# A change to a kernel

A Trainium2 kernel in raw Bass. Each change is traced through the code before it is run; then its result is given, and at the end why.

## The kernel

This version passes the check below. Parts that the changes do not touch are left out, as marked.

~~~python
import numpy as np
import concourse.bass as bass
from concourse import mybir
from contextlib import ExitStack, contextmanager
FP32 = mybir.dt.float32
F32R = mybir.dt.float32r
BF16 = mybir.dt.bfloat16
F16 = mybir.dt.float16
I16 = mybir.dt.int16
U32 = mybir.dt.uint32
ALU = mybir.AluOpType
ACT = mybir.ActivationFunctionType
AX = mybir.AxisListType
P = 128
B = 16
D = 512
KT = D // P
C = 4
J = B // C
CW = J * P
E = 8
HU = 256
HT = HU // P
UW = KT * HU + HT * D
# ... lines 25 to 31 left out
GN_EPS = 1e-3
SCALE = float(1.0 / np.sqrt(128.0))
# ... lines 34 to 39 stand in the diff
                  ("in_scale", 4 * KT), ("head_wb", 8), ("b1", 2 * U), ("smooth", Q * 8), ("gamma", KT), ("beta", KT)):
    COLS[_name] = (_n, _n + _w)
# ... lines 42 to 45 left out
def ramp(b):
    return bass.ds(b * P, P)
# ... lines 48 to 52 left out
def cleared_semaphores(nc, names):
    sems = [nc.alloc_semaphore(n) for n in names]
# ... lines 55 to 57 left out
def tile_statistics(nc, env, dve, stats, count, tiles, done=0):
# ... lines 59 to 63 left out
def three_products(nc, out, a_hi, a_lo, b_hi, b_lo, first, last):
    nc.tensor.matmul(out, a_hi, b_hi, start=first, stop=False)
    nc.tensor.matmul(out, a_hi, b_lo, start=False, stop=False)
    return nc.tensor.matmul(out, a_lo, b_hi, start=False, stop=last)
# ... lines 68 to 77 left out
        self.nc, self.env, self.rows, self.lo, self.hi, self.hs = nc, env, rows, lo, hi, hs
        self.lo_rest, self.hi_rest = lo_plain, hi_plain
        self.first, self.count = first, last - first
        self.dram, self.dram_plain = env.dram["w_half"], env.dram["w_plain"]
        (rows_in0, rows_in1, self.summed, self.centred, self.hi_in, self.lo_in, self.hi_st, lo_st0, lo_st1) = sems
# ... lines 83 to 137 left out
        rows, lo, k = self.rows[n % 2], self.lo, self.where(n)[1]
# ... lines 139 to 149 left out
class LateWeights(ReadyWeights):
    def at(self, i, delay):
        if not isinstance(i, int):
            return None
        n, rest = divmod(i - LATE_FIRST - delay, LATE_EVERY)
        return n if rest == 0 and 0 <= n < self.count else None
# ... lines 156 to 177 left out
    def hi_segs(self, act, n, segs):
# ... lines 179 to 183 left out
        for _, a, b, f in segs:
            self.nc.scalar.activation(self.hi[:, a:b], rows[:, a:b], ACT.Copy,
                                      scale=self.env.wfac[:, f * KT + k:f * KT + k + 1])
    def hi_plain(self, act, n):
        self.nc.scalar.activation(self.hi_rest[:], self.rows[n % 2][:, self.PLAIN:], ACT.Copy).then_inc(self.hi_in, 1)
    def lo_segs(self, dve, n, segs):
        rows, lo, k = self.rows[n % 2], self.lo, self.where(n)[1]
        dve.wait_ge(self.hi_in, n + 1)
        if segs[0] is self.SEGS[0]:
            self.lo_free(dve, n)
        for _, a, b, f in segs:
            self.nc.vector.scalar_tensor_tensor(lo[:, a:b], rows[:, a:b],
                                                self.env.wfac[:, f * KT + k:f * KT + k + 1],
                                                self.hi[:, a:b], ALU.mult, ALU.subtract)
# ... lines 198 to 207 stand in the diff
            return mem.at("a_" + name, kb, shape, dt)
# ... lines 209 to 215 stand in the diff
        self.wg_raw = self.wT[:, :, 0:D]
        self.wo = [at("wo_" + n, 32 + 8 * i, [P, KT, D], F32R) for i, n in enumerate(("hi", "lo"))]
        self.wo_raw = at("wo_raw", 40, [P, KT, D])
        self.wh, self.a_T, self.mask, self.whT = (at(n, 48 + 2 * i, [P, KT, P]) for i, n in enumerate(
            ("wh", "a_T", "mask", "whT")))
        self.cn = at("cn", 56, [P, J, D])
        self.wg = [at("wg_" + n, 64 + 8 * i, [P, KT, D], F32R) for i, n in enumerate(("hi", "lo"))]
        self.hi = [at(f"xT_hi{i}", 80 + 8 * i, [P, KT, CW], F32R) for i in range(2)]
        self.lo = [at(f"xT_lo{i}", 96 + 8 * i, [P, KT, CW], F32R) for i in range(2)]
        self.xn = [at(f"xn{i}", 112 + 8 * i, [P, J, D]) for i in range(2)]
        self.cT = [at(f"cT{i}", 128 + 8 * i, [P, J, KT, P]) for i in range(2)]
        self.pT = at("pT", 144, [P, KT, CW])
        self.m = [at("m_" + n, 152 + 2 * i, [P, KT, P], F32R) for i, n in enumerate(("hi", "lo"))]
# ... lines 229 to 234 stand in the diff
        env, dram = self.env, self.env.dram
# ... lines 236 to 245 left out
        rows(3)
# ... lines 247 to 266 stand in the diff
    def tensor(self, pe):
        nc, env = self.nc, self.env
        bank = env.bank
# ... lines 270 to 276 left out
        def turn(c):
            pe.wait_ge(self.normed, c * J + J)
            pe.wait_ge(self.p_sb, c * KT)
            for k in range(KT):
                for j in range(J):
                    last = nc.tensor.transpose(bank[k][:, ramp(j)], self.xn[c % 2][:, j, ramp(k)], env.ident[:])
                last.then_inc(self.turned, 1)
# ... lines 284 to 288 left out
        def gated(c, fs):
            for f in fs:
                n = c * KT + f
                if n == 0:
                    pe.wait_ge(self.wg_lo, 1)
                if n >= 2:
                    pe.wait_ge(self.w_sb, n - 1)
                for k in range(KT):
# ... lines 297 to 302 stand in the diff
                pe.wait_ge(self.s_add, c)
            pe.wait_ge(self.p_sb, c * KT + KT)
# ... lines 305 to 308 left out
            last.then_inc(self.s_ps, 1)
# ... lines 310 to 325 left out
    def scalar(self, act):
        nc, env = self.nc, self.env
        bank = env.bank
# ... lines 329 to 332 left out
        def high(c):
# ... lines 334 to 339 stand in the diff
        act.wait_ge(self.m_ps, 1)
        nc.scalar.activation(self.m[0][:], bank[7][:].rearrange("p (h n) -> p h n", h=KT), ACT.Copy
                             ).then_inc(self.m_split, 1)
        act.wait_ge(self.wg_in, 16)
        nc.scalar.activation(self.wg[0][:], self.wg_raw, ACT.Copy).then_inc(self.wg_hi, 1)
        high(0)
        roots_of(1)
        for c in range(C):
            for h in range(KT):
                act.wait_ge(self.p_ps, c * KT + h + 1)
                if c:
                    act.wait_ge(self.s_ps, c)
                nc.scalar.activation(self.pT[:, h, :], bank[h][:], ACT.Copy).then_inc(self.p_sb, 1)
            for f in range(KT):
                act.wait_ge(self.w_ps, c * KT + f + 1)
                nc.scalar.activation(self.wT[:, f, c * CW:(c + 1) * CW], bank[5 + f % 2][:], ACT.Relu
# ... lines 356 to 366 stand in the diff
        def statistics(c):
# ... lines 368 to 420 left out
        def half_constants():
# ... lines 422 to 439 left out
            dve.wait_ge(steps, 6)
# ... lines 441 to 446 stand in the diff
        v.tensor_tensor(self.m[1][:], bank[7][:].rearrange("p (h n) -> p h n", h=KT), self.m[0][:].bitcast(FP32),
                        ALU.subtract).then_inc(self.m_split, 1)
# ... lines 449 to 454 left out
        constants()
# ... lines 456 to 468 stand in the diff
        dve.wait_ge(self.s_add, C)
        v.tensor_tensor(m1, s_T, mask, ALU.mult).then_inc(self.chain, 1)
        dve.wait_ge(self.chain, 1)
# ... lines 472 to 477 stand in the diff
    def __init__(self, nc, env, mem, sems, re, so):
        self.nc, self.env, self.re, self.so = nc, env, re, so
        def at(name, kb, shape, dt=FP32):
            return mem.at("v_" + name, kb, shape, dt)
        (self.u_ps, self.u_sb, self.o_ps, self.o_in, self.stat, self.aggr, self.eps_in, self.root, self.recip, self.y_n,
         self.t_ps, self.y_T, self.z_in, self.hi_in, self.lo_in, self.out_ps, self.x_in, self.final) = sems
# ... lines 484 to 526 left out
        nc, env, re, so = self.nc, self.env, self.re, self.so
        bank = env.bank
# ... lines 529 to 585 left out
        nc, env = self.nc, self.env
        bank = env.bank
# ... lines 588 to 624 left out
        nc, env, re, so = self.nc, self.env, self.re, self.so
        bank, v, st, mv = env.bank, nc.vector, self.st, self.mv
# ... lines 627 to 686 left out
def retention(nc, env, mem, so):
    with ExitStack() as ctx:
        sems = ctx.enter_context(cleared_semaphores(nc, ["a_" + n for n in Retention.A] + ["v_" + n for n in Values.A]))
# ... lines 690 to 712 left out
class Route:
    def __init__(self, sb):
        self.gates = sb("t_gates", [P, 2, B])
        self.pos = sb("t_pos", [P, 2, B], U32)
# ... lines 717 to 722 stand in the diff
        self.tok_in, self.word_in, self.b1_in, self.b2_in, self.gT_in = (
            ctx.enter_context(nc.semaphore("r_" + n)) for n in ("tok_in", "word_in", "b1_in", "b2_in", "gT_in"))
class Count:
    def __init__(self):
        self.now = 0
    def one(self):
        self.now += 1
        return 1
class Sorting:
    N = SLOTS_N
    def __init__(self, nc, env, ctx, mem, xT, route, units):
        self.nc, self.env, self.xT, self.route, self.units = nc, env, xT, route, units
        at = [78.0]
        def sb(name, shape, dt=FP32):
            kb = at[0]
            at[0] += -(-int(np.prod(shape[1:])) // 8) * 32 / KB
            return mem.at("r_" + name, kb, shape, dt)
# ... lines 740 to 743 left out
        self.lg, self.top, self.idf, self.posn = (sb(n, [P, B, E]) for n in ("lg", "top", "idf", "posn"))
# ... lines 745 to 747 left out
        self.tri, self.ones, self.cols = (sb(n, [P, P]) for n in ("tri", "ones", "cols"))
# ... lines 749 to 766 left out
        self.same, self.picked = mem.at("r_same", 170, [P, self.N, E]), mem.at("r_picked", 171.25, [P, self.N, E])
        (self.wg_in, self.wg_hi, self.wg_lo, self.normed, self.turned, self.hi_in, self.lo_in,
         self.lps, self.lsb, self.tps, self.lg_in, self.dif_in, self.e1_in, self.made, self.pad_in, self.scan_in, self.sort_ps,
         self.at_in, self.b2_raw_in, self.b2_hi_in, self.g_in, self.gtp, self.steps, self.gate_steps,
         self.ve_in, self.rs_in) = (
             ctx.enter_context(nc.semaphore("r_" + n)) for n in (
# ... lines 773 to 787 left out
        dram = self.env.dram
# ... lines 789 to 821 left out
        env = self.env
# ... lines 823 to 827 left out
    def turn(self, pe, c):
        pe.wait_ge(self.normed, c * J + J)
        for k in range(KT):
            if c:
                pe.wait_ge(self.lo_in, (c - 1) * KT + k + 1)
            for j in range(J):
                last = self.nc.tensor.transpose(self.env.bank[k][:, ramp(j)], self.xn[c][:, j, ramp(k)], self.env.ident[:])
            last.then_inc(self.turned, 1)
# ... lines 836 to 875 left out
        for first in (0, E + 1):
            nc.gpsimd.memset(gpad[:, :, :, first + E:first + E + 1], 1.0).then_inc(self.pad_in, 1)
    def tensor(self, pe, sh):
        nc, env = self.nc, self.env
        bank, ident = env.bank, env.ident
# ... lines 881 to 915 left out
        nc, env = self.nc, self.env
# ... lines 917 to 921 left out
        nc, env = self.nc, self.env
# ... lines 923 to 937 left out
        nc, env = self.nc, self.env
        act.wait_ge(self.gtp, 1)
        nc.scalar.activation(self.route.gT[:], env.bank[7][:], ACT.Copy).then_inc(self.route.gT_in, 1)
    def vector(self, dve, sh):
        nc, env, route, N = self.nc, self.env, self.route, self.N
        v = nc.vector
        bank, cols, oh, eos = env.bank, self.cols, self.oh, self.eos
        n_ = Count()
        steps = self.steps
# ... lines 947 to 994 left out
        end = self.tiles[1][:, 4:]
# ... lines 996 to 1039 left out
        v.tensor_tensor(self.same[:], cols[:, 0:E].unsqueeze(1).broadcast_to([P, N, E]),
                             eos[:, 0:N].unsqueeze(2).broadcast_to([P, N, E]), ALU.is_equal).then_inc(steps, n_.one())
        b1 = env.cols("b1")[:, 0:2 * E].rearrange("p (e i) -> p i e", i=HT)
        for i in range(HT):
            dve.wait_ge(steps, n_.now)
            v.tensor_tensor(self.picked[:], self.same[:], b1[:, i].unsqueeze(1).broadcast_to([P, N, E]), ALU.mult).then_inc(steps, n_.one())
# ... lines 1046 to 1051 stand in the diff
        n_ = Count()
        steps = self.gate_steps
# ... lines 1054 to 1056 left out
        v.tensor_copy(route.pos[:], self.posf[:]).then_inc(steps, n_.one())
        v.tensor_tensor(graw[:, 1, :], self.e1[:], graw[:, 0, :], ALU.mult).then_inc(steps, n_.one())
# ... lines 1059 to 1068 left out
        for first in (0, E + 1):
# ... lines 1070 to 1082 left out
def round_fp8(nc, dve, done, count, y, q):
    half, bits = y.bitcast(F16), y.bitcast(I16)
# ... lines 1085 to 1091 left out
class Memory:
    def __init__(self, nc, base):
        self.nc, self.base = nc, base
    def at(self, name, kb, shape, dt=FP32):
        return self.nc.alloc_sbuf_tensor_at(name, shape, dt, offset=self.base + int(kb * KB))
class UnitWeights:
# ... lines 1098 to 1103 stand in the diff
        self.first_hi = [mem.at(f"f_hi{i}", 160 + 4 * i, [P, KT, HU], F32R) for i in range(2)]
        self.first_lo, self.first_raw = ([mem.at(f"f_{n}{i}", kb, [P, KT, HU], dt) for i, kb in enumerate((153.125, 168))]
                                         for n, dt in (("lo", F32R), ("raw", FP32)))
# ... lines 1107 to 1113 stand in the diff
    def hi_part(self, act, u):
        act.wait_ge((self.raw_in0, self.raw_in1)[u], 16)
        self.nc.scalar.activation(self.hi[u][:], self.raw[u][:], ACT.Copy).then_inc(self.hi_in, 1)
    def lo_part(self, dve, u):
        dve.wait_ge(self.hi_in, u + 1)
        self.nc.vector.tensor_tensor(self.lo[u][:], self.raw[u][:], self.hi[u][:].bitcast(FP32), ALU.subtract
                                     ).then_inc(self.lo_in, 1)
# ... lines 1121 to 1125 left out
class Routed:
    DIGITS = 8
    FIRST_LOW = (2, 3, 6, 7)
# ... lines 1129 to 1142 stand in the diff
        pool.wait_ge(self.route.tok_in, 1)
        for c in range(C):
            pool.wait_ge(self.so.rows_st[c], 16)
        for s in range(SLOTS_N):
            if s >= 2:
                pool.wait_ge(self.turned, s - 1)
            self.nc.gpsimd.indirect_dma_start(
                self.rows[s % 2][:], None, self.env.dram["x_rows"],
                bass.IndirectOffsetOnAxis(ap=self.route.tok[:, s:s + 1], axis=0)).then_inc(self.rows_in[s % 2], 16)
# ... lines 1152 to 1158 stand in the diff
        last.then_inc(self.turned, 1)
    def base(self, s):
# ... lines 1161 to 1164 left out
                                         skip_runtime_bounds_check_because="three bits of the word")
        self.bases[s] = expert * UW
# ... lines 1167 to 1187 stand in the diff
            pe.wait_ge(self.route.gT_in, 1)
        if s >= 2:
            pe.wait_ge(self.y_in, s - 1)
        for i in range(HT):
            last = self.nc.tensor.matmul(self.env.bank[6 + s % 2][:], self.hT[s % 2][:, i, :],
                                         self.units.experts[:, bass.ds(self.bases[s] + (KT * HU + i * D), D)],
# ... lines 1194 to 1241 stand in the diff
                y_out(s)
            if s >= 0 and s % 4 == 3 and s // 4 < self.ready.count:
                self.ready.hi_part(act, s // 4)
            if s == SLOTS_N - 3:
                act.wait_ge(self.ready.hi_st, self.ready.STORED * self.ready.count)
                self.units.hi_part(act, 0)
        act.wait_ge(self.y_ps, SLOTS_N)
# ... lines 1249 to 1262 stand in the diff
                self.ready.lo_part(dve, s // 4 - 1)
# ... lines 1264 to 1286 left out
class SharedAndQuantised:
    FS = 2 * HT
    def __init__(self, nc, env, ctx, mem, xT, units, hidden, ready, routed, n2, route, so):
        self.nc, self.env, self.xT, self.units, self.hid, self.ready, self.ro, self.route = (
            nc, env, xT, units, hidden, ready, routed, route)
# ... lines 1292 to 1301 left out
        (self.h_ps, self.h_in, self.lo_in, self.y_ps, self.x_in, self.stats, self.chain, self.n2_in, self.normed,
         self.turned, self.copied, self.y_in, self.clamped, self.whole, self.q_in, stored0, stored1) = (
             ctx.enter_context(nc.semaphore("z_" + n)) for n in (
# ... lines 1305 to 1310 left out
    FIRST_BANKS = (4, 5, 2, 6)
# ... lines 1312 to 1324 left out
    def first_gelu(self, act, f):
        nc, env = self.nc, self.env
        act.wait_ge(self.h_ps, self.FS)
        bank, bias = env.bank[self.FIRST_BANKS[f]], env.col("b1", 2 * E + f)
        nc.scalar.activation(self.h0[:, f, :], bank[:], ACT.Gelu, bias=bias)
        nc.scalar.activation(self.h0_hi[:, f, :], bank[:], ACT.Gelu, bias=bias).then_inc(self.h_in, 1)
    def first_low(self, dve, f):
        dve.wait_ge(self.h_in, f + 1)
        self.nc.vector.tensor_tensor(self.h0_lo[:, f, :], self.h0[:, f, :], self.h0_hi[:, f, :].bitcast(FP32),
                                     ALU.subtract).then_inc(self.lo_in, 1)
    def hidden(self, pe, c, fs):
        nc, env = self.nc, self.env
        for f in fs:
            u, i = divmod(f, HT)
# ... lines 1339 to 1345 stand in the diff
                last = three_products(nc, env.bank[f % 2][:], self.w1[u][0][:, k, ramp(i)], self.w1[u][1][:, k, ramp(i)],
                                      self.xT[0][:, ck(c, k)], self.xT[1][:, ck_lo(c, k)], k == 0, k == KT - 1)
            last.then_inc(self.h_ps, 1)
    def outputs(self, pe, c, js=range(J)):
        nc, env = self.nc, self.env
        for j in js:
# ... lines 1352 to 1359 stand in the diff
            nc.tensor.matmul(env.bank[2 + j % 2][:], self.route.gT[32 * c:32 * c + 32, ramp(j)],
                             self.route.b2[32 * c:32 * c + 32, :], start=True, stop=False)
            for f in range(self.FS):
                u, i = divmod(f, HT)
                if j == 0:
                    pe.wait_ge(self.lo_in, c * self.FS + f + 1)
# ... lines 1366 to 1369 left out
    def turn(self, pe, c):
        nc, env = self.nc, self.env
        pe.wait_ge(self.normed, c * J + J)
        for k in range(KT):
            if c:
                pe.wait_ge(self.y_in, (c * KT - KT + k + 1) * 4)
            else:
                pe.wait_ge(self.ro.y_in, SLOTS_N)
            for j in range(J):
                last = nc.tensor.transpose(env.bank[4 + k][:, ramp(j)], self.xn[:, j, ramp(k)], env.ident[:])
            last.then_inc(self.turned, 1)
# ... lines 1381 to 1392 left out
    def gelu(self, act, c, f):
        nc, env = self.nc, self.env
# ... lines 1395 to 1398 left out
        bias = env.col("b1", 2 * E + f)
# ... lines 1400 to 1402 left out
        nc, env = self.nc, self.env
# ... lines 1404 to 1452 left out
        nc, env = self.nc, self.env
        a, half = self.n2[0][:], self.n2[3][:]
# ... lines 1455 to 1473 left out
        nc, env = self.nc, self.env
# ... lines 1475 to 1480 left out
        nc, env = self.nc, self.env
# ... lines 1482 to 1490 left out
        nc, env = self.nc, self.env
# ... lines 1492 to 1497 left out
        nc, env = self.nc, self.env
# ... lines 1499 to 1575 left out
        nc, env = self.nc, self.env
# ... lines 1577 to 1584 left out
class Dense:
    STEPS = 7 + J
    def __init__(self, nc, env, ctx, mem, home, late, wp_in, a_ps, e_in, x_in, mhalf):
        self.nc, self.env, self.late = nc, env, late
        self.wp_in, self.a_ps, self.e_in, self.rows_in, self.mhalf = wp_in, a_ps, e_in, x_in, mhalf
        def at(name, kb, shape, dt=FP32):
            return mem.at("d_" + name, kb, shape, dt)
        kv, kvx, wq, wqx, spare = (SLOTS[h] for h in home)
        self.raw, self.w = {}, {}
        for name, hi, lo, n in (("gate1", 149, 147, P), ("up", spare, spare + 8, D), ("down", 139, 131, D),
                                ("expert", kv, kv + 8, D)):
            self.raw[name] = at("raw_" + name, lo, [P, KT, n])
            self.w[name] = [at(f"{name}_hi", hi, [P, KT, n], F32R), at(f"{name}_lo", lo, [P, KT, n], F32R)]
        self.hi = [at(f"xT_hi{c}", kb, [P, KT, CW], F32R) for c, kb in enumerate((kvx, wq, wqx, 64))]
        self.lo = [at(f"xT_lo{c}", kb, [P, KT, CW], F32R) for c, kb in enumerate((kvx + 8, 122, wqx + 8, 72))]
# ... lines 1600 to 1603 left out
        self.lg, self.top = (at(n, kb, [P, B, 8]) for n, kb in (("lg", 159.5), ("top", 172)))
# ... lines 1605 to 1612 left out
        self.bank = env.bank
# ... lines 1614 to 1635 left out
        last = self.nc.scalar.activation(self.w[name][0][:, a:b, :], self.raw[name][:, a:b, :], ACT.Copy)
# ... lines 1637 to 1641 left out
        hi, lo = self.w[name]
# ... lines 1643 to 1646 left out
        last = self.nc.vector.tensor_tensor(lo[:, a:b, :], self.raw[name][:, a:b, :], hi[:, a:b, :].bitcast(FP32),
                                            ALU.subtract)
# ... lines 1649 to 1659 left out
        nc, env, s = self.nc, self.env, slice(c * J, c * J + J)
# ... lines 1661 to 1665 left out
        env = self.env
# ... lines 1667 to 1675 left out
    def turn(self, pe, c, ks):
        pe.wait_ge(self.normed, c * J + J)
        for k in ks:
            if c * KT + k >= 2:
                pe.wait_ge(self.lo_in, c * KT + k - 1)
            if c == 3 and k == 1:
                pe.wait_ge(self.gates, 1)
            for j in range(J):
                last = self.nc.tensor.transpose(self.bank[2 + k % 2][:, ramp(j)], self.xn[c][:, j, ramp(k)],
                                                self.env.ident[:])
            last.then_inc(self.turned, 1)
# ... lines 1687 to 1743 left out
        v, s, first = self.nc.vector, slice(c * J, c * J + J), self.STEPS * c
# ... lines 1745 to 1757 left out
        v, s, gates, first = self.nc.vector, slice(c * J, c * J + J), self.gates, self.STEPS * c + 2 + J
# ... lines 1759 to 1769 left out
    def up(self, pe, c, f):
        if c == 0 and f == 0:
            pe.wait_ge(self.wlo, self.n["up"])
            pe.wait_ge(self.lo_in, KT)
            pe.wait_ge(self.e_in, 3 * Q * B)
        if c * KT + f >= 2:
            pe.wait_ge(self.hlo, c * KT + f - 1)
        w = self.w["up"]
        for k in range(KT):
            last = three_products(self.nc, self.bank[f % 2][:], w[0][:, k, ramp(f)], w[1][:, k, ramp(f)],
                                  self.hi[c][:, k, :], self.lo[c][:, k, :], k == 0, k == KT - 1)
        last.then_inc(self.h_ps, 1)
# ... lines 1782 to 1909 left out
def attention(nc, env, ctx, mem, ready, late, sh):
    n_ = "t_"
    def sb(name, kb, shape, dt=FP32):
        return mem.at(n_ + name, kb, shape, dt)
    NH = 2 * QH + 2 * QG
    KH = 2 * QH
# ... lines 1916 to 1946 left out
    bank = env.bank
    b3 = [bank[i][:].rearrange("p (h n) -> p h n", n=P) for i in range(8)]
    M = Q * B
    FIRST, LOOPS = 3, 4
# ... lines 1951 to 1961 left out
    def steps(eng, step, end=M - 1):
# ... lines 1963 to 1984 left out
        def context(m):
            if m == 0:
                sp.wait_ge(sh.lo_in, C * sh.FS)
            elif m == 1:
                sp.wait_ge(sh.y_ps, C * J)
            if m:
                sp.wait_ge(clo_in, m)
            sp.dma_start((cr if m else cr0)[:], env.dram["ctxT"][m % B]).then_inc(cr_in, 16)
# ... lines 1993 to 2069 left out
        def context(m):
            pool.wait_ge(cr_in, m * 16 + 16)
            if later(m, 2):
                pool.wait_ge(a_ps, m * 2)
            env.carry(pool)
            nc.gpsimd.tensor_scalar(c_hi[:], cr[:], 1.0, None, ALU.mult).then_inc(chi_in, 1)
            pool.wait_ge(chi_in, m + 1)
            nc.gpsimd.tensor_tensor(c_lo[:], cr[:], c_hi[:].bitcast(FP32), ALU.subtract).then_inc(clo_in, 1)
# ... lines 2078 to 2154 left out
        def turn(m):
            if later(m, 1):
                pe.wait_ge(ex_in, m * 2 - 1)
            else:
                pe.wait_ge(sh.copied, KT)
            for part, (out, heads) in enumerate(((4, range(KH, NH)), (0, range(0, QH)), (1, range(QH, KH)))):
                pe.wait_ge(n_in, m * 4 + part + 2)
                for n, h in enumerate(heads):
                    last = nc.tensor.transpose(b3[out][:, n, :], hn[:, h, :], env.ident[:])
                last.then_inc(t_ps, 1)
# ... lines 2165 to 2547 left out
def sorted_to_attention(nc, env, xT, units, mem, hs, n2, route, so):
    PL = ReadyWeights.PLAIN
    with ExitStack() as ctx:
        ready = ReadyWeights(nc, env, [ctx.enter_context(nc.semaphore("w_" + n)) for n in ReadyWeights.NAMES],
# ... lines 2552 to 2562 left out
        ro = Routed(nc, env, ctx, mem, units, ready, route, so)
# ... lines 2564 to 2596 left out
def build(nc, dram):
    env = Env()
    env.dram = dram
    with ExitStack() as top:
        def sb(ctx, name, shape, dt=FP32):
            return ctx.enter_context(nc.sbuf_tensor(name, shape, dt))
        env.bank = [top.enter_context(nc.psum_tensor(f"bank{i}", [P, D], FP32)) for i in range(8)]
        env.x_res = top.enter_context(nc.sbuf_tensor("x_res", [P, B, D], FP32, side="right"))
# ... lines 2605 to 2610 stand in the diff
        env.ident = sb(top, "ident", [P, P])
        env.fold = sb(top, "fold", [P, E])
        env.gate_tanh = sb(top, "gate_tanh", [P, 4])
        env.st = sb(top, "st", [P, B, 6])
        env.mv = sb(top, "mv", [P, B, 2])
        env.rstd = sb(top, "rstd", [P, B])
        env.moe = sb(top, "moe", [P, B])
        env.col = lambda name, i: env.par[:, COLS[name][0] + i:COLS[name][0] + i + 1]
        env.cols = lambda name: env.par[:, COLS[name][0]:COLS[name][1]]
# ... lines 2620 to 2623 left out
        env.carry = carry
        env.qa = sb(top, "qa", [P, 4 * KT])
        env.qb = sb(top, "qb", [P, 4 * KT])
        env.wfac = sb(top, "wfac", [P, 4 * KT])
        env.smooth8 = sb(top, "smooth8", [P, Q * 8])
# ... lines 2629 to 2634 stand in the diff
            n2 = [sb(ph, f"z_n2_{i}", [P, J]) for i in range(4)]
            route = Route(lambda name, shape, dt=FP32: sb(ph, name, shape, dt))
            mem = Memory(nc, -(-nc.sbuf_base // 32) * 32)
            route.place(nc, ph, mem)
            xT = [mem.at("b_xT" + n, 32 * i, [P, KT * B * P], F32R) for i, n in enumerate(("hi", "lo"))]
            units = UnitWeights(nc, env, ph, mem)
# ... lines 2641 to 2643 left out
def laid_out(i):
# ... lines 2645 to 2671 left out
    b1 = np.concatenate([i["L0_ffn_b1"], i["L0_ffn_shared_b1"].reshape(2, HU)], 0)
# ... lines 2673 to 2679 left out
    for q in range(Q):
        a, b = q * QH * P, (q + 1) * QH * P
        c, d = q * QG * P, (q + 1) * QG * P
        cols = np.concatenate([wq[a:b], wqx[a:b], wv[c:d], wk[c:d], wkv[c:d], wkv[E * P + c:E * P + d]], 0).T
        quarters.append(rows(cols))
        half = wp.shape[1] // 2
# ... lines 2686 to 2708 left out
    arrays, dram = {}, {}
    for name, a in laid_out({k: np.asarray(v) for k, v in inputs.items()}).items():
        arrays[f"in_{name}_dram"] = a
        dram[name] = nc.dram_tensor(f"in_{name}_dram", a.shape, mybir.dt.from_np(a.dtype), kind="ExternalInput").ap()
# ... lines 2713 to 2716 left out
~~~

## The check

Each version is built for the chip and then run in the instruction-level simulator with its race detector on. The run must end, and the outputs must be finite and agree with the reference within bounds. A version can fail by a data race, a semaphore race, a deadlock, NaN or inf, wrong values, a read of memory that it has not written, or a refusal by the build. The simulator fills memory that was never written with NaN and refuses most reads of bytes that still belong to an earlier tile. The race detector takes semaphore waits and drains, with what follows from them, as order. Queue order serves between TensorE's matmuls and transposes, except in the row-tile case below; on another engine it does not order a compute instruction's write after an earlier compute instruction's read, whatever the distance. It also counts as data races, when nothing orders them, two engines on one PSUM bank and 32-partition quadrant, reads included; two matmuls from different row tiles of one tiling mode into one bank and quadrant; and two Pool instructions in which different Q7 cores both read or both write the same 16 partitions, the cores being counted from each operand's start partition. A wait on an engine's compute instruction covers its earlier compute instructions. Most reads of SBUF or PSUM bytes last written under another tensor's name are refused, padding included.

## Change 1, to the kernel above

~~~diff
--- before.py
+++ after.py
@@ -34,6 +34,10 @@
 SLOTS_N = 2 * B + E - 1
 EXPONENT = 0x7F800000
 ROOM = 16.0
+XS = 2.0 ** 10
+W1_TOP = 2.0 ** 13
+W1_LEAST = 1e-30
+W1_GROUPS = ((0, 1, 2), (3, 4, 5), (6, 7))
 COLS = {}
 _n = 0
 for _name, _w in (("g_xattn", 2), ("g_ffn", 2), ("w_scale", 4), ("proj_scale", 2), ("ln_w", KT), ("ln_b", KT),
@@ -198,10 +202,14 @@
     def lo_plain(self, dve, n):
         self.nc.vector.tensor_tensor(self.lo_rest[n % 2][:], self.rows[n % 2][:, self.PLAIN:],
                                      self.hi_rest[:].bitcast(FP32), ALU.subtract).then_inc(self.lo_in, 1)
+W1_AT = ((1, 0), (2, 1), (3, 0))
+W1_HI = {(1, 0): (0,), (1, 1): (1,), (1, 2): (2,), (2, 1): (3,), (2, 2): (4, 5), (3, 0): (6, 7)}
 class Retention:
     A = ("par_in", "scales_in", "ones", "tanh", "x_in1", "x_in2", "x_in3", "tile_in0", "tile_in1", "tile_in2", "tile_in3", "whT_in", "wh_in", "mask_in", "wg_in", "wo_in",
          "cn_in", "cT_in0", "cT_in1", "stats", "eps_in", "roots", "recip", "normed", "turned", "hi_in", "lo_in", "wg_hi",
-         "wg_lo", "m_ps", "m_split", "p_ps", "p_sb", "s_ps", "s_add", "w_ps", "w_sb", "chain", "wo_hi", "wo_lo", "consts", "halves")
+         "wg_lo", "m_ps", "m_split", "p_ps", "p_sb", "s_ps", "s_add", "w_ps", "w_sb", "chain", "wo_hi", "wo_lo", "consts", "halves",
+         "w1_in0", "w1_in1", "w1_in2", "w1_in3", "w1_most", "w1_sum", "w1_steps", "w1_sig", "w1_hi", "w1_lo",
+         "w1_st0", "w1_st1", "w1_st2", "w1_st3")
     def __init__(self, nc, env, mem, sems):
         self.nc, self.env = nc, env
         def at(name, kb, shape, dt=FP32):
@@ -209,7 +217,10 @@
         (self.par_in, self.scales_in, self.ones, self.tanh, x_in1, x_in2, x_in3, tile_in0, tile_in1, tile_in2, tile_in3, self.whT_in,
          self.wh_in, self.mask_in, self.wg_in, self.wo_in, self.cn_in, cT_in0, cT_in1, self.stats, self.eps_in, self.roots, self.recip, self.normed, self.turned,
          self.hi_in, self.lo_in, self.wg_hi, self.wg_lo, self.m_ps, self.m_split, self.p_ps, self.p_sb, self.s_ps,
-         self.s_add, self.w_ps, self.w_sb, self.chain, self.wo_hi, self.wo_lo, self.consts, self.halves) = sems
+         self.s_add, self.w_ps, self.w_sb, self.chain, self.wo_hi, self.wo_lo, self.consts, self.halves,
+         w1_in0, w1_in1, w1_in2, w1_in3, self.w1_most, self.w1_sum, self.w1_steps, self.w1_sig, self.w1_hi, self.w1_lo,
+         w1_st0, w1_st1, w1_st2, w1_st3) = sems
+        self.w1_in, self.w1_st = (w1_in0, w1_in1, w1_in2, w1_in3), (w1_st0, w1_st1, w1_st2, w1_st3)
         self.x_in, self.cT_in = (None, x_in1, x_in2, x_in3), (cT_in0, cT_in1)
         self.tile_in = (tile_in0, tile_in1, tile_in2, tile_in3)
         self.wT = at("wT", 0, [P, KT, B * P])
@@ -229,6 +240,13 @@
         self.var, self.root = (at(n, 156 + i / 16, [P, B]) for i, n in enumerate(("var", "root")))
         self.inv, self.sinv = at("inv", 156.125, [P, 4 * KT]), at("sinv", 156.25, [P, Q * 8])
         self.scales = at("scales", 160, [P, 4, D])
+        self.w1_raw = [at(f"w1_raw{e}", kb, [P, KT * HU]) for e, kb in enumerate((32, 36, 56, 60, 32, 36, 112, 116))]
+        self.w1_half = [at(f"w1_half{e}", kb, [P, 2, KT * HU], F16)
+                        for e, kb in enumerate((40, 44, 168, 160, 164, 168, 160, 164))]
+        self.ones_pp = at("ones_pp", 159, [P, P])
+        self.w1_max, self.w1_top, self.w1_scale = (at("w1_" + n, 159.5 + i / 16, [P, E])
+                                                   for i, n in enumerate(("max", "top", "scale")))
+        self.w1_pow, self.w1_inv = (at("w1_" + n, 159.75 + i / 16, [P, E], U32) for i, n in enumerate(("pow", "inv")))
         self.most, self.factor = at("most", 156.5, [P, 4]), at("factor", 156.625, [P, 4])
         self.power, self.inverse = (at(n, 156.75 + i / 8, [P, 4], U32) for i, n in enumerate(("power", "inverse")))
     def sync(self, sp):
@@ -247,20 +265,49 @@
         sp.dma_start(self.mask[:].rearrange("p h n -> p (h n)"), dram["mask"]).then_inc(self.mask_in, 16)
         sp.dma_start(self.wh[:], dram["Wh"]).then_inc(self.wh_in, 16)
         sp.dma_start(self.scales[:].rearrange("p f n -> p (f n)"), dram["scales"]).then_inc(self.scales_in, 16)
-        for c in range(C):
+        def context(c):
             if c >= 2:
                 sp.wait_ge(self.s_ps, c - 1)
             sp.dma_start(self.cT[c % 2][:], dram["ctxT"][c * J:(c + 1) * J].rearrange("b p k t -> p b k t")
                          ).then_inc(self.cT_in[c % 2], 16)
-            if c == 1:
-                sp.dma_start(self.wo_raw[:], dram["wo"]).then_inc(self.wo_in, 16)
-                sp.dma_start(self.cn[:], dram["ctx"][0:J].rearrange("b p n -> p b n")).then_inc(self.cn_in, 16)
+        def load_w1(e):
+            if e in (4, 5):
+                sp.wait_ge(self.w1_lo, e - 3)
+            if e == 6:
+                sp.wait_ge(self.turned, 3 * KT)
+            sp.dma_start(self.w1_raw[e][:], dram["w_units"][e][:, 0:KT * HU]).then_inc(self.w1_in[e % 4], 16)
+        def store_w1(e):
+            sp.wait_ge(self.w1_lo, e + 1)
+            sp.dma_start(dram["w1_half"][e], self.w1_half[e][:]).then_inc(self.w1_st[e % 4], 16)
+        context(0)
+        context(1)
+        for e in range(4):
+            load_w1(e)
+        context(2)
+        for e in range(2):
+            store_w1(e)
+            load_w1(e + 4)
+        store_w1(2)
+        context(3)
+        load_w1(6)
+        load_w1(7)
+        for e in range(2):
+            sp.wait_ge(self.w1_st[e], 16)
+        sp.dma_start(self.wo_raw[:], dram["wo"]).then_inc(self.wo_in, 16)
+        for e in range(3, 6):
+            store_w1(e)
+        sp.dma_start(self.cn[:], dram["ctx"][0:J].rearrange("b p n -> p b n")).then_inc(self.cn_in, 16)
+        for e in range(6, E):
+            store_w1(e)
+        for n in range(4):
+            sp.wait_ge(self.w1_st[n], 32)
     def gpsimd(self, pool):
         nc, env = self.nc, self.env
         nc.gpsimd.memset(env.ident[:], 0.0).then_inc(self.ones, 1)
         pool.wait_ge(self.ones, 1)
         nc.gpsimd.affine_select(out=env.ident[:], in_=env.ident[:], compare_op=ALU.not_equal, fill=1.0,
                                 base=0, pattern=[[-1, P]], channel_multiplier=1).then_inc(self.ones, 1)
+        nc.gpsimd.memset(self.ones_pp[:], 1.0).then_inc(self.ones, 1)
         pool.wait_ge(self.wg_hi, 1)
         nc.gpsimd.tensor_tensor(self.wg[1][:], self.wg_raw, self.wg[0][:].bitcast(FP32), ALU.subtract
                                 ).then_inc(self.wg_lo, 1)
@@ -297,6 +344,15 @@
                     last = three_products(nc, bank[5 + f % 2][:], self.wg[0][:, k, ramp(f)], self.wg[1][:, k, ramp(f)],
                                           self.hi[c % 2][:, k, :], self.lo[c % 2][:, k, :], k == 0, k == KT - 1)
                 last.then_inc(self.w_ps, 1)
+                if (c, f) in W1_AT:
+                    maxima_summed(c - 1)
+        def maxima_summed(g):
+            a, b = W1_GROUPS[g][0], W1_GROUPS[g][-1] + 1
+            if g == 0:
+                pe.wait_ge(self.ones, 3)
+            pe.wait_ge(self.w1_most, b)
+            nc.tensor.matmul(bank[7][:, a:b], self.ones_pp[:], self.w1_max[:, a:b], start=True, stop=True
+                             ).then_inc(self.w1_sum, 1)
         def scored(c):
             pe.wait_ge(self.cT_in[c % 2], c // 2 * 16 + 16)
             if c:
@@ -334,6 +390,13 @@
             for k in range(KT):
                 act.wait_ge(self.turned, c * KT + k + 1)
                 nc.scalar.activation(self.hi[c % 2][:, k, :], bank[k][:], ACT.Copy).then_inc(self.hi_in, 1)
+        def w1_high(e):
+            g = e // 3
+            act.wait_ge(self.w1_sig, g + 1)
+            if e >= 5:
+                act.wait_ge(self.w1_st[(e - 3) % 4], 16 * ((e - 3) // 4 + 1))
+            nc.scalar.activation(self.w1_half[e][:, 0, :], self.w1_raw[e][:], ACT.Copy, scale=self.w1_scale[:, e:e + 1]
+                                 ).then_inc(self.w1_hi, 1)
         act.wait_ge(self.par_in, 16)
         nc.scalar.activation(env.gate_tanh[:], env.par[:, 0:4], ACT.Tanh).then_inc(self.tanh, 1)
         roots_of(0)
@@ -356,11 +419,14 @@
                                      ).then_inc(self.w_sb, 1)
                 if c == 0 and f < 2:
                     roots_of(2 + f)
+                for e in W1_HI.get((c, f), ()):
+                    w1_high(e)
+                if c == C - 1 and f == 0:
+                    act.wait_ge(self.wo_in, 16)
+                    act.wait_ge(self.w1_lo, 6)
+                    nc.scalar.activation(self.wo[0][:], self.wo_raw[:], ACT.Copy).then_inc(self.wo_hi, 1)
             if c + 1 < C:
                 high(c + 1)
-            if c == 1:
-                act.wait_ge(self.wo_in, 16)
-                nc.scalar.activation(self.wo[0][:], self.wo_raw[:], ACT.Copy).then_inc(self.wo_hi, 1)
     def vector(self, dve):
         nc, env = self.nc, self.env
         bank, v = env.bank, nc.vector
@@ -441,6 +507,29 @@
             for i in range(4):
                 v.tensor_scalar(env.wfac[:, i * KT:(i + 1) * KT], ins[:, i * KT:(i + 1) * KT], env.col("w_scale", i),
                                 self.factor[:, i:i + 1], ALU.mult, ALU.mult).then_inc(steps, 1)
+        def w1_halves(g):
+            first, end = W1_GROUPS[g][0], W1_GROUPS[g][-1] + 1
+            steps, done, cols = self.w1_steps, 3 * g, slice(first, end)
+            for e in W1_GROUPS[g]:
+                dve.wait_ge(self.w1_in[e % 4], 16 * (e // 4 + 1))
+                v.tensor_reduce(self.w1_max[:, e:e + 1], self.w1_raw[e][:], op=ALU.max, axis=AX.X,
+                                apply_absolute_value=True).then_inc(self.w1_most, 1)
+            dve.wait_ge(self.w1_sum, g + 1)
+            v.tensor_scalar(self.w1_top[:, cols], bank[7][:, cols], W1_LEAST, None, ALU.max).then_inc(steps, 1)
+            dve.wait_ge(steps, done + 1)
+            v.tensor_scalar(self.w1_pow[:, cols], self.w1_top[:, cols].bitcast(U32), EXPONENT, None, ALU.bitwise_and
+                            ).then_inc(steps, 1)
+            dve.wait_ge(steps, done + 2)
+            v.tensor_scalar(self.w1_inv[:, cols], self.w1_pow[:, cols], EXPONENT, None, ALU.bitwise_xor
+                            ).then_inc(steps, 1)
+            v.tensor_scalar(env.w1_unit[:, cols], self.w1_pow[:, cols].bitcast(FP32), 0.5 / (W1_TOP * XS), None, ALU.mult)
+            dve.wait_ge(steps, done + 3)
+            v.tensor_scalar(self.w1_scale[:, cols], self.w1_inv[:, cols].bitcast(FP32), W1_TOP, None, ALU.mult
+                            ).then_inc(self.w1_sig, 1)
+            for e in W1_GROUPS[g]:
+                dve.wait_ge(self.w1_hi, e + 1)
+                v.scalar_tensor_tensor(self.w1_half[e][:, 1, :], self.w1_raw[e][:], self.w1_scale[:, e:e + 1],
+                                       self.w1_half[e][:, 0, :], ALU.mult, ALU.subtract).then_inc(self.w1_lo, 1)
         statistics(0)
         normalise(0)
         dve.wait_ge(self.m_split, 1)
@@ -456,13 +545,14 @@
         low(1)
         normalise(3)
         added(0)
+        w1_halves(0)
         low(2)
         half_constants()
         added(1)
-        dve.wait_ge(self.wo_hi, 1)
-        v.tensor_tensor(self.wo[1][:], self.wo_raw[:], self.wo[0][:].bitcast(FP32), ALU.subtract).then_inc(self.wo_lo, 1)
+        w1_halves(1)
         low(3)
         added(2)
+        w1_halves(2)
         added(3)
         dve.wait_ge(self.mask_in, 16)
         dve.wait_ge(self.m_ps, 1)
@@ -472,6 +562,8 @@
         v.scalar_tensor_tensor(s_T, m1, -1.0, m1, ALU.mult, ALU.max).then_inc(self.chain, 1)
         dve.wait_ge(self.chain, 2)
         v.tensor_scalar(s_T, s_T, 1.0, None, ALU.max).then_inc(self.chain, 1)
+        dve.wait_ge(self.wo_hi, 1)
+        v.tensor_tensor(self.wo[1][:], self.wo_raw[:], self.wo[0][:].bitcast(FP32), ALU.subtract).then_inc(self.wo_lo, 1)
 class Values:
     A = ("u_ps", "u_sb", "o_ps", "o_in", "stat", "aggr", "eps_in", "root", "recip", "y_n", "t_ps", "y_T", "z_in", "hi_in",
          "lo_in", "out_ps", "x_in", "final")
@@ -717,6 +809,7 @@
         self.tok = sb("t_tok", [P, SLOTS_N], U32)
         self.packed = sb("t_packed", [P, 5], U32)
         self.b1 = sb("t_b1", [P, HT, SLOTS_N])
+        self.unit = sb("t_unit", [P, SLOTS_N])
     def place(self, nc, ctx, mem):
         self.gT = mem.at("r_gT", 164, [P, CW], F32R)
         self.b2 = mem.at("r_b2", 166, [P, D], F32R)
@@ -1046,6 +1139,10 @@
             dve.wait_ge(steps, n_.now)
             v.tensor_reduce(route.b1[:, i, :], self.picked[:], op=ALU.add, axis=AX.X).then_inc(route.b1_in, 1)
             dve.wait_ge(route.b1_in, i + 1)
+        v.tensor_tensor(self.picked[:], self.same[:], env.w1_unit[:].unsqueeze(1).broadcast_to([P, N, E]), ALU.mult
+                        ).then_inc(steps, n_.one())
+        dve.wait_ge(steps, n_.now)
+        v.tensor_reduce(route.unit[:], self.picked[:], op=ALU.add, axis=AX.X).then_inc(route.b1_in, 1)
     def gates(self, dve):
         nc, env, route = self.nc, self.env, self.route
         v = nc.vector
@@ -1098,6 +1195,7 @@
     def __init__(self, nc, env, ctx, mem):
         self.nc, self.env = nc, env
         self.experts = mem.at("e_w", 88, [P, E * UW])
+        self.experts16 = mem.at("e_w1", 88, [P, E * 2 * UW], F16)
         self.raw = [mem.at(f"z_raw{i}", 72 + 8 * i, [P, UW]) for i in range(2)]
         self.hi = [mem.at(f"z_w_hi{i}", 64 + 32 * i, [P, UW], F32R) for i in range(2)]
         self.lo = [mem.at(f"z_w_lo{i}", 72 + 32 * i, [P, UW], F32R) for i in range(2)]
@@ -1107,7 +1205,11 @@
         self.experts_in, self.raw_in0, self.raw_in1, self.hi_in, self.lo_in = (
             ctx.enter_context(nc.semaphore("u_" + n)) for n in ("experts_in", "raw_in0", "raw_in1", "hi_in", "lo_in"))
     def load_expert(self, sp, u):
-        sp.dma_start(self.experts[:, u * UW:(u + 1) * UW], self.env.dram["w_units"][u]).then_inc(self.experts_in, 16)
+        first, second = u * UW, u * UW + KT * HU
+        sp.dma_start(self.experts16[:, 2 * first:2 * second], self.env.dram["w1_half"][u].rearrange("p s n -> p (s n)")
+                     ).then_inc(self.experts_in, 16)
+        sp.dma_start(self.experts[:, second:first + UW], self.env.dram["w_units"][u][:, KT * HU:]
+                     ).then_inc(self.experts_in, 16)
     def load_shared(self, sp, ready, u):
         sp.wait_ge(ready.lo_st[u], ready.STORED * (ready.count // 2))
         sp.dma_start(self.raw[u][:], self.env.dram["w_units"][E + u]).then_inc((self.raw_in0, self.raw_in1)[u], 16)
@@ -1129,14 +1231,13 @@
     def __init__(self, nc, env, ctx, mem, units, ready, route, sorting):
         self.nc, self.env, self.units, self.ready, self.route, self.so = nc, env, units, ready, route, sorting
         self.rows = [mem.at(f"s_rows{i}", 152 + 2 * i, [P, D]) for i in range(2)]
-        self.xT = [mem.at(f"s_xT{i}", 156 + 2 * i, [P, KT, P]) for i in range(2)]
-        self.h = [mem.at(f"s_h{i}", 160 + i, [P, HU]) for i in range(2)]
+        self.x_hi, self.x_lo = ([mem.at(f"s_x_{n}{i}", kb + i, [P, KT, P], F16) for i in range(2)]
+                                for n, kb in (("hi", 156), ("lo", 158)))
         self.hT = [mem.at(f"s_hT{i}", 162 + i, [P, HT, P]) for i in range(2)]
         self.y = [mem.at(f"s_y{i}", 168 + 2 * i, [P, D]) for i in range(2)]
-        (rows_in0, rows_in1, self.turned, self.xT_in, self.up_ps, self.h_in, self.hturned, self.g_in, self.y_ps, self.y_in,
+        (rows_in0, rows_in1, self.turned, self.hi_in, self.lo_in, self.up_ps, self.g_in, self.y_ps, self.y_in,
          y_st0, y_st1) = (ctx.enter_context(nc.semaphore("s_" + n)) for n in (
-             "rows_in0", "rows_in1", "turned", "xT_in", "up_ps", "h_in", "hturned", "g_in", "y_ps", "y_in",
-             "y_st0", "y_st1"))
+             "rows_in0", "rows_in1", "turned", "hi_in", "lo_in", "up_ps", "g_in", "y_ps", "y_in", "y_st0", "y_st1"))
         self.rows_in, self.y_st = (rows_in0, rows_in1), (y_st0, y_st1)
         self.bases = {}
     def gpsimd(self, pool):
@@ -1152,7 +1253,7 @@
     def turn(self, pe, s):
         pe.wait_ge(self.rows_in[s % 2], 16 * (s // 2) + 16)
         if s >= 2:
-            pe.wait_ge(self.xT_in, s - 1)
+            pe.wait_ge(self.lo_in, s - 1)
         for k in range(KT):
             last = self.nc.tensor.transpose(self.env.bank[s % 2][:, ramp(k)], self.rows[s % 2][:, ramp(k)],
                                             self.env.ident[:])
@@ -1167,21 +1268,17 @@
         return self.bases[s]
     def up(self, pe, s):
         base = self.base(s)
-        pe.wait_ge(self.xT_in, s + 1)
-        if s >= 2:
-            pe.wait_ge(self.h_in, s - 1)
-        for k in range(KT):
-            last = self.nc.tensor.matmul(self.env.bank[2 + s % 2][:, 0:HU], self.xT[s % 2][:, k, :],
-                                         self.units.experts[:, bass.ds(base + k * HU, HU)], start=k == 0, stop=k == KT - 1)
-        last.then_inc(self.up_ps, 1)
-    def turn_hidden(self, pe, s):
-        pe.wait_ge(self.h_in, s + 1)
+        pe.wait_ge(self.lo_in, s + 1)
         if s >= 2:
             pe.wait_ge(self.g_in, s - 1)
+        out, x_hi, x_lo = self.env.bank[4 + s % 2], self.x_hi[s % 2], self.x_lo[s % 2]
         for i in range(HT):
-            last = self.nc.tensor.transpose(self.env.bank[4 + s % 2][:, ramp(i)], self.h[s % 2][:, ramp(i)],
-                                            self.env.ident[:])
-        last.then_inc(self.hturned, 1)
+            for k in range(KT):
+                w_hi, w_lo = (self.units.experts16[:, bass.ds(base * 2 + half * KT * HU + k * HU + i * P, P)]
+                              for half in range(2))
+                last = three_products(self.nc, out[:, ramp(i)], w_hi, w_lo, x_hi[:, k, :], x_lo[:, k, :], k == 0,
+                                      k == KT - 1)
+        last.then_inc(self.up_ps, 1)
     def down(self, pe, s):
         pe.wait_ge(self.g_in, s + 1)
         if s == 1:
@@ -1194,48 +1291,46 @@
                                          start=i == 0, stop=i == HT - 1)
         last.then_inc(self.y_ps, 1)
     def tensor(self, pe):
-        for s in range(-3, SLOTS_N):
+        for s in range(-2, SLOTS_N):
+            if s == -1:
+                pe.wait_ge(self.route.word_in, 1)
+                pe.wait_ge(self.units.experts_in, 32 * E)
+            if s + 2 < SLOTS_N:
+                self.turn(pe, s + 2)
             if s == -2:
-                pe.wait_ge(self.route.word_in, 1)
-                pe.wait_ge(self.units.experts_in, 16 * E)
-            if s == -1:
                 self.so.turn_gates(pe)
-            if s + 3 < SLOTS_N:
-                self.turn(pe, s + 3)
-            if 0 <= s + 2 < SLOTS_N:
-                self.up(pe, s + 2)
             if 0 <= s + 1 < SLOTS_N:
-                self.turn_hidden(pe, s + 1)
+                self.up(pe, s + 1)
             if s >= 0:
                 self.down(pe, s)
     def scalar(self, act):
         nc, env = self.nc, self.env
-        def xT_out(s):
+        def x_high(s):
             act.wait_ge(self.turned, s + 1)
             if s >= 2:
                 act.wait_ge(self.up_ps, s - 1)
-            nc.scalar.activation(self.xT[s % 2][:].rearrange("p k n -> p (k n)"), env.bank[s % 2][:], ACT.Copy
-                                 ).then_inc(self.xT_in, 1)
+            nc.scalar.activation(self.x_hi[s % 2][:].rearrange("p k n -> p (k n)"), env.bank[s % 2][:], ACT.Copy, scale=XS
+                                 ).then_inc(self.hi_in, 1)
         def gelu(s):
             if s == 0:
-                act.wait_ge(self.route.b1_in, HT)
-            act.wait_ge(self.hturned, s + 1)
+                act.wait_ge(self.route.b1_in, HT + 1)
+            act.wait_ge(self.up_ps, s + 1)
             if s >= 2:
                 act.wait_ge(self.y_ps, s - 1)
             for i in range(HT):
                 last = nc.scalar.activation(self.hT[s % 2][:, i, :], env.bank[4 + s % 2][:, ramp(i)], ACT.Gelu,
-                                            bias=self.route.b1[:, i, s:s + 1])
+                                            bias=self.route.b1[:, i, s:s + 1], scale=self.route.unit[:, s:s + 1])
             last.then_inc(self.g_in, 1)
         def y_out(s):
             act.wait_ge(self.y_ps, s + 1)
             if s >= 2:
                 act.wait_ge(self.y_st[s % 2], 16 * (s // 2))
             nc.scalar.activation(self.y[s % 2][:], env.bank[6 + s % 2][:], ACT.Copy).then_inc(self.y_in, 1)
-        for s in range(-3, SLOTS_N):
-            if s == -1:
+        for s in range(-2, SLOTS_N):
+            if s + 2 < SLOTS_N:
+                x_high(s + 2)
+            if s == -2:
                 self.so.gates_out(act)
-            if s + 3 < SLOTS_N:
-                xT_out(s + 3)
             if 0 <= s + 1 < SLOTS_N:
                 gelu(s + 1)
             if s >= 0:
@@ -1249,14 +1344,16 @@
         self.units.hi_part(act, 1)
     def vector(self, dve, sh):
         nc, env = self.nc, self.env
-        def h_out(s):
-            dve.wait_ge(self.up_ps, s + 1)
+        def x_low(s):
+            dve.wait_ge(self.hi_in, s + 1)
             if s >= 2:
-                dve.wait_ge(self.hturned, s - 1)
-            nc.vector.tensor_copy(self.h[s % 2][:], env.bank[2 + s % 2][:, 0:HU]).then_inc(self.h_in, 1)
+                dve.wait_ge(self.up_ps, s - 1)
+            nc.vector.scalar_tensor_tensor(self.x_lo[s % 2][:].rearrange("p k n -> p (k n)"), env.bank[s % 2][:], XS,
+                                           self.x_hi[s % 2][:].rearrange("p k n -> p (k n)"), ALU.mult, ALU.subtract
+                                           ).then_inc(self.lo_in, 1)
         for s in range(-2, SLOTS_N):
             if s + 2 < SLOTS_N:
-                h_out(s + 2)
+                x_low(s + 2)
             if s >= 0 and s % 4 == 1 and s // 4 < self.ready.count:
                 self.ready.centre(dve, s // 4)
             if s % 4 == 0 and 0 < s // 4 <= self.ready.count:
@@ -1339,7 +1436,7 @@
             if c == 1 and i == 0:
                 pe.wait_ge(self.units.lo_in, u + 1)
             if c == 1 and f < 2:
-                pe.wait_ge(self.ro.xT_in, SLOTS_N)
+                pe.wait_ge(self.ro.lo_in, SLOTS_N)
             else:
                 pe.wait_ge(self.h_in, c * self.FS + f - 1)
             for k in range(KT):
@@ -1352,8 +1449,6 @@
             n = c * J + j
             if n >= 2:
                 pe.wait_ge(self.x_in, n - 1)
-            else:
-                pe.wait_ge(self.ro.h_in, SLOTS_N)
             if c == 0 and j == 0:
                 pe.wait_ge(self.route.b2_in, 1)
                 pe.wait_ge(self.route.gT_in, 1)
@@ -2605,6 +2700,7 @@
         dram["xq_scratch"] = nc.dram_tensor("xq_scratch", (B, P, KT, 4 * P), F16, kind="Internal").ap()
         dram["w_half"] = nc.dram_tensor("w_half", (Q, 3, P, 2, KT, D), F16, kind="Internal").ap()
         dram["w_plain"] = nc.dram_tensor("w_plain", (Q, P, 2, KT, D), FP32, kind="Internal").ap()
+        dram["w1_half"] = nc.dram_tensor("w1_half", (E, P, 2, KT * HU), F16, kind="Internal").ap()
         dram["x_rows"] = nc.dram_tensor("x_rows", (B * P, D), FP32, kind="Internal").ap()
         dram["y_rows"] = nc.dram_tensor("y_rows", (SLOTS_N * P, D), FP32, kind="Internal").ap()
         env.par = sb(top, "par", [P, NPAR])
@@ -2629,6 +2725,7 @@
         env.coef = sb(top, "coef", [P, 2])
         env.q_wb = sb(top, "q_wb", [P, 4])
         env.k_w = sb(top, "k_w", [P, 1])
+        env.w1_unit = sb(top, "w1_unit", [P, E])
         env.sigma = sb(top, "sigma", [P, 4])
         hs = [sb(top, f"w_hs{i}", [P, 12]) for i in range(2)]
         with ExitStack() as ph:
~~~

### Trace

1. Diff inventory.
- Constants XS, W1_TOP, W1_LEAST, W1_GROUPS (0-2, 3-5, 6-7).
- W1_AT, W1_HI and fourteen new Retention semaphores, among them w1_in0..3 and w1_st0..3.
- SBUF: w1_raw (4 KiB each) at 32, 36, 56, 60, 32, 36, 112, 116; w1_half (4 KiB each) at 40, 44, 168, 160, 164, 168, 160, 164; ones_pp at 159; small tiles from 159.5.
- SP order: contexts, W1 loads and stores, wo and cn moved later.
- Pool: memset of ones_pp, ones reaches 3.
- PE: maxima_summed into bank 7. ACT: w1_high, wo split moved. DVE: w1_halves, wo_lo moved to the end.
- Route: unit. Sorting: reduction into it, third b1_in.
- UnitWeights: experts16 alias at 88, two DMAs per expert.
- Routed: x_hi, x_lo, fp16 up product straight into banks 4/5; h and turn_hidden gone.
- Shared: waits on ro.lo_in; the ro.h_in wait gone.
- build: w1_half in DRAM, w1_unit.

2. Do the scales fit fp16? With p the power of two in the summed maxima, inv is 2/p, so scale is 2^14/p. Since |w| < 2p, the scaled weight stays below 2^15. unit = p*0.5/(2^13*XS) is exactly 1/(scale*XS). With XS = 1024, x overflows only from 64, and a 512-wide normalised row without gain stays near 22.6. The arithmetic holds.

3. Bank 7. The PE wait `pe.wait_ge(self.w1_most, b)` takes 3, 6, 8. DVE's reductions of group g+1 follow its bank 7 read of group g, so w1_most orders the next matmul after that read. The first use follows the m_split reads, since DVE itself waited m_split 1. Columns 0:3, 3:6, 6:8 are written before they are read. The bank that `scored` uses is on a left-out line, so nothing is concluded from it.

4. w1_steps. Each group adds top, pow, inv: 3, 6, 9, with waits done+1, +2, +3. unit reads pow after done+2. scale reads inv after done+3. ACT waits w1_sig g+1 before reading scale; DVE waits w1_hi e+1. Each same-engine dependency has its wait.

5. SBUF reuse. raw4 and raw5 overwrite raw0 and raw1 after w1_lo 1 and 2. raw6 and raw7 lie in xn[0] (112-120), and `sp.wait_ge(self.turned, 3 * KT)` is turn(2), its last reader. half3 at 160 covers scales; w1_high(3) waits w1_sig 2, which DVE raises after half_constants. wo_raw at 40 follows w1_st[0] and [1]; wo_hi at 32 follows w1_lo 6; cn at 56 follows store 5's wait w1_lo 6. half5 waits w1_st[2], half6 waits w1_st[3], half7 waits w1_st[0] at 32. All bytes are guarded.

6. Store semaphores. Store 4 reuses w1_st[0] and store 5 reuses w1_st[1] after SP waited both at 16. Store 6 reuses w1_st[2]; it needs w1_lo 7, so ACT has passed its w1_st[2] wait for e=5. Store 7 reuses w1_st[3] after w1_lo 8, past ACT's wait for e=6. The final waits at 32 match two stores each.

7. Load semaphores: can load e+4 add to w1_in[e%4] before load e was observed? Load 4 waits w1_lo 1, behind DVE's wait w1_in[0] >= 16. Load 5 waits w1_lo 2, behind w1_in[1]. Load 6 comes after store_w1(2), which waits w1_lo 3, behind w1_in[2]. Load 7 uses w1_in[3], whose first user is load 3. Expert 3 belongs to group 1, so its only observer is `dve.wait_ge(self.w1_in[e % 4], 16 * (e // 4 + 1))` in w1_halves(1).

8. What has SP seen at load 7? s_ps 1, w1_lo 1, 2 and 3, s_ps 2 (context 3) and turned 12. w1_lo 3 comes from w1_halves(0), before w1_halves(1) in DVE order. s_ps 2 is scored(1); DVE's added(1) needs it before w1_halves(1) starts. turned 12 is turn(2), which waits normed 12 and p_sb 8. normalise(2)'s count is complete no later than normalise(3), ahead of w1_halves(0), and gated(2, 1), where PE first waits for w1_most 6, needs the rows that turn(2) transposes. None of these implies that w1_in[3] reached 16 or that DVE passed the wait.

9. So with load 3 still in flight, load 7 may be issued and its engines may add to w1_in[3]. DVE's wait for 16 can then be met by a mixture of the two loads. The DMA page of the Trainium skill warns of exactly this: two DMAs in flight sharing one semaphore let the later one's early completions fill the count, and one issuing queue gives no completion order. Raw7 and raw3 are separate bytes, but the reduction of raw3 could read before its data landed. This is a semaphore race by dependency, even if load 3 ends early in simulated time.

10. Does a deadlock come first? Group 0: DVE reduces, PE matmuls at (1,0), ACT highs at (1,0), (1,1), (1,2), DVE lows; no cycle appears. Group 1: loads 4 and 5 need w1_lo 1 and 2 only; PE (2,1), then ACT (2,1). Group 2: loads 6 and 7 need turned 12; w1_high(7) needs store 4, which needs w1_lo 5. PE's main loop is left out, so scored(c-1) before gated(c, 0) is not confirmed there; the printed lines show no cycle.

11. Routed. x_hi 156-158 and x_lo 158-160 are 1 KiB per slot. Turn s waits lo_in s-1, which follows hi_in, so both bank readers are done. ACT and DVE reads of that bank are chained by hi_in. Up s waits g_in s-1 for banks 4/5. x_high(s) and x_low(s) overwrite x slots after up_ps s-1. experts_in is 32*8 for two DMAs each. Index base*2 + half*1024 + k*256 + i*128 matches the layout written under e_w1. b1_in reaches HT+1 = 3. Banks 2/3 lost their only Routed user, so the removed h_in wait is not missed. fp16 operands on both sides are legal.

12. Space: about 192 bytes more in the permanent and route tiles; NPAR is not printed, so no total is formed.

13. Weighing: everything closes except w1_in[3] between loads 3 and 7, where every schedule lacks an ordering edge. The forecast is a semaphore race report at DVE's group 1 wait on expert 3. The remaining doubt is whether left-out PE lines or the detector's treatment of one queue supplies the missing order.

Verdict before the run: it fails with a semaphore race (chance of passing: 27 in 100).

### Result

The version failed with a semaphore race.

~~~text
SemaphoreRace: DVE (I-1800) waits for semaphore $188 a_w1_in3 >= 16, which can be met by SP (I-209) (incremented it to 16) and also by SP (I-226) (incremented it to 32): on hardware the wait may pass after either.
~~~

## Trying a fix

Step 9 found it: I-1800 is DVE's wait on a_w1_in3 for expert 3, I-209 load 3, I-226 load 7. SP can be made to see that wait passed before load 7; w1_most at 4 is its earliest printed proof. Loads 4 to 6 already have theirs through w1_lo.

~~~diff
--- before.py
+++ after.py
@@ -276,4 +276,6 @@
             if e == 6:
                 sp.wait_ge(self.turned, 3 * KT)
+            if e == 7:
+                sp.wait_ge(self.w1_most, 4)
             sp.dma_start(self.w1_raw[e][:], dram["w_units"][e][:, 0:KT * HU]).then_inc(self.w1_in[e % 4], 16)
         def store_w1(e):
~~~

The fourth w1_most comes from expert 3's reduction, behind DVE's wait, so load 7's increment is ordered after it. That reduction needs loads 0 to 3 and work before w1_halves(1); contexts 0 to 3 are already issued, so no cycle shows. No count or byte changes. The risk is a second fault that the first hid, in left-out PE order, the SBUF total or the new Routed pipeline. Chance of passing: 75 in 100.

The patched version passed the check.

The run confirms that the wait on `w1_most` 4 removes the reported race and that no other fault shows in the check; the patched version was not run on a chip. It cures the fault, because expert 3's reduction raises that count behind DVE's wait. What it gives up is an overlap: load 7, and the `wo` load behind it on SP's queue, cannot be issued before that reduction is done. Stores 3 to 7 and the `cn` load already followed it, since store 3 waits for `w1_lo` 4.

## Why change 1 failed

When two DMAs share a semaphore, an increment that a `>=` wait did not count is safe only when it is ordered after the wait, or after the increments that the wait counted. That rule comes from the race check, and load 7 met neither half of it. Before the change nothing had to protect these lines: `Retention` had no `w1_in` semaphores and SP issued no W1 loads there.

A chip could be harmed (not run). The DMA page of the Trainium skill says that two in-flight DMAs sharing a semaphore can fill the count before the first has landed. DVE could then take the maximum over stale bytes of `w1_raw[3]`.

The trace in hindsight. The forecast was right: step 7 isolated load 3's only observer, step 8 listed what SP had seen by load 7, and step 9 reached the race. Step 10 is false where it says "loads 4 and 5 need w1_lo 1 and 2 only": `context(2)`, earlier on SP's queue, also makes them follow `s_ps` 1. Step 10 also left PE's order open, and step 3 left the bank of `scored` open. Step 2's size of x rested on unprinted lines. The patched version's pass settles these doubts for the check. The failing run settles the doubt in step 13: neither hidden PE lines nor queue order supplied the missing edge.

To carry over. When DMA loads rotate over a few semaphores, check for each reuse that the issuing queue has waited on something the consumer raises after its wait for the previous load on that semaphore, or that the reuse is ordered after that load's full count, especially where consumer groups (three experts here) do not match the rotation (four semaphores).
